# A change to a kernel

A Trainium2 kernel in raw Bass. Each change is traced through the code before it is run; then its result is given, and at the end why.

## The inputs

From the reference program:

~~~python
kernel_name = 'mk_gnn_resnorm_d1_gnn_r8_fc685f'
_drawn_inputs = setup_inputs
def setup_inputs(seed: int=0):
    np.random.seed(seed)
    _w = jnp.asarray
    def _rec_inputs():
        import jax
        import jax.numpy as jnp
        _gk = jax.random.key(seed)
        x = -8.776e-05 + 1 * jax.random.normal(jax.random.fold_in(_gk, 1), (6250, 512), jnp.float32)
        src = jax.random.randint(jax.random.fold_in(_gk, 2), (100000,), 0, 6250, jnp.int32)
        dst = jax.random.randint(jax.random.fold_in(_gk, 3), (100000,), 0, 6250, jnp.int32)
        _o = jnp.argsort(dst, stable=True)
        src = src[_o]
        dst = dst[_o]
        return (x, src, dst)
    x, src, dst = _rec_inputs()
    def _L0_gnn_setup():
        import jax, jax.numpy as jnp
        import numpy as np
        N_NODES = 1250
        N_EDGES = 20000
        D_IN = 512
        D_HID = 1024
        key = jax.random.key(seed)
        ks = jax.random.split(key, 8)
        feat = jax.random.normal(ks[0], (N_NODES, D_IN), dtype=jnp.float32)
        W1 = jax.random.normal(ks[1], (D_IN, D_HID), dtype=jnp.float32) * (1.0 / np.sqrt(D_IN))
        b1 = jnp.zeros((D_HID,), dtype=jnp.float32)
        W2 = jax.random.normal(ks[2], (D_HID, D_IN), dtype=jnp.float32) * (1.0 / np.sqrt(D_HID))
        b2 = jnp.zeros((D_IN,), dtype=jnp.float32)
        eps = jnp.zeros((1,), dtype=jnp.float32)
        src = jax.random.randint(ks[3], (N_EDGES,), 0, N_NODES, dtype=jnp.int32)
        dst = jax.random.randint(ks[4], (N_EDGES,), 0, N_NODES, dtype=jnp.int32)
        return {'feat': feat, 'W1': W1, 'b1': b1, 'W2': W2, 'b2': b2, 'eps': eps, 'src': src, 'dst': dst}
    _L0_gnn_all = _L0_gnn_setup()
    _L0_gnn_in = {k: v for k, v in _L0_gnn_all.items() if k in ('W1', 'b1', 'W2', 'b2', 'eps')}
    del _L0_gnn_all
    return {'x': x, 'src': src, 'dst': dst, 'L0_gnn_W1': _L0_gnn_in['W1'], 'L0_gnn_b1': _L0_gnn_in['b1'], 'L0_gnn_W2': _L0_gnn_in['W2'], 'L0_gnn_b2': _L0_gnn_in['b2'], 'L0_gnn_eps': _L0_gnn_in['eps']}
def setup_inputs(seed=0):
    import zlib
    import numpy as np
    out = dict(_drawn_inputs(seed))
    spreads = {'L0_gnn_b1': (0.0, 0.392), 'L0_gnn_b2': (0.0, 0.27)}
    factors = {}
    for name, (base, spread) in spreads.items():
        noise = np.random.default_rng([zlib.crc32(name.encode()), seed]).standard_normal(out[name].shape)
        drawn = base * np.exp(spread * noise) if base else spread * noise
        out[name] = jnp.asarray(drawn.astype(out[name].dtype))
    for name, factor in factors.items():
        out[name] = (out[name] * factor).astype(out[name].dtype)
    return out
~~~

## The kernel

This version passes the check below. Parts that the changes do not touch are left out, as marked.

~~~python
from contextlib import ExitStack
import concourse.bass as bass
from concourse import mybir
F32 = mybir.dt.float32
F32R = mybir.dt.float32r
I32 = mybir.dt.int32
ALU = mybir.AluOpType
ACT = mybir.ActivationFunctionType
AX = mybir.AxisListType
P = 128
N = 6250
E = 100000
D = 512
HID = 1024
TN = 125
TILES = N // TN
GROUPS = TILES // 2
SLOTS = 16
WIN = SLOTS * P
AHEAD = 3
TC = D // P
HC = HID // P
HALVES = HID // D
L1_PRODUCTS = HALVES * TC * 3
L2_PRODUCTS = HC * 3
ROW = 160
RP = 125
BLK = E // (ROW * RP)
GT = 125
GTILES = E // GT
WPIECES = 8
ROOM = (0, 1, 2, 0, 1, 0, 1, 0)
LN_EPS = 1e-5
FAR = 1.0e6
assert TN * TILES == N and ROW * RP * BLK == E and GT * GTILES == E
QN = 32
QUARTERS = 4
QSPAN = QN * (E // N)
FIRST = (0, 3, 7, 11)
LAST = (4, 8, 12, 15)
SLACK = 128
AT = tuple(sum(LAST[r] - FIRST[r] + 1 for r in range(q)) for q in range(QUARTERS))
PLACES = AT[3] + LAST[3] - FIRST[3] + 1
BOUNDS = TILES * QUARTERS
BHALF = BOUNDS // 2
FRONT = -1
BACK = SLOTS
HALF = TILES // 2
SHARED = 4
MARGIN = 16
SCAN = MARGIN + HALF + 1
BATCHES = ((0, 3, 7, 11), (4, 8, 12, 13), (1, 5, 9, 14), (2, 6, 10, 15))
SUMS = (((0, 0), (1, 3), (2, 7), (3, 11), (0, 3), (1, 7), (2, 11), (3, BACK)),
        ((0, 4), (1, 4), (2, 8), (3, 12), (0, FRONT), (1, 8), (2, 12), (3, 13)),
        ((0, 1), (1, 5), (2, 9), (3, 14)),
        ((0, 2), (1, 6), (2, 10), (3, 15)))
NB = len(BATCHES)
assert sorted(k for b in BATCHES for k in b) == list(range(SLOTS))
assert (sorted(qk for b in SUMS for qk in b if qk[1] not in (FRONT, BACK))
        == [(q, k) for q in range(QUARTERS) for k in range(FIRST[q], LAST[q] + 1)])
L1_SHARE = (13, 11, 0, 0)
L2_SHARE = (0, 0, 12, 12)
UNTIL_TURN = 4
L1_UNTIL_TURN = 16
L2_UNTIL_TURN = 4
assert sum(L1_SHARE) == L1_PRODUCTS and sum(L2_SHARE) == L2_PRODUCTS
BESIDE = ((1, "w", 4), (1, "x", 0), (3, "w", 5), (4, "x", 1), (4, "w", 6), (5, "w", 7),
          (6, "x", 2), (7, "x", 3))
ROWS_AFTER = 8
FIRST_GATHERS = 2
EARLY = 36
PAIRS_AFTER = 2
PREP_BELOW = 2
PREP_ROWIDX = PREP_BELOW + 1
PREP_TABLES = PREP_ROWIDX + 2
PREP_BOUNDARY = PREP_TABLES + 3 + 4
CONSTS = 10
SHARED_ROWS = 9
def build(nc, x, src, dst, W1, b1, W2, b2, eps, out):
    neigh = nc.dram_tensor("neigh", (N, D), F32, kind="Internal").ap()
    one_pair = nc.dram_tensor("one_pair", (TILES + AHEAD, 2 * WIN), I32, kind="Internal").ap()
    pairs = nc.dram_tensor("pairs", (E + WIN, 2), I32, kind="Internal").ap()
    with ExitStack() as ctx:
        def sb(name, shape, dt):
            return ctx.enter_context(nc.sbuf_tensor(name, shape, dt))
        def pb(name, shape):
            return ctx.enter_context(nc.psum_tensor(name, shape, F32))
        def sem(name):
            return ctx.enter_context(nc.semaphore(name))
        w1 = [sb(f"w1_{s}", [P, TC, HID], F32R) for s in ("hi", "lo")]
        w2 = [sb(f"w2_{s}", [P, HC, D], F32R) for s in ("hi", "lo")]
        raw = sb("raw", [P, 2, SLOTS, D], F32)
        shared = sb("shared", [P, SHARED, D], F32)
        onehot = sb("onehot", [P, 2, PLACES, QN], F32)
        onehot_shared = sb("onehot_shared", [P, 4, 2, QN], F32)
        place_shared = sb("place_shared", [P, TILES + AHEAD, 2], F32)
        edge_shared = sb("edge_shared", [P, SHARED], I32)
        pair_shared = sb("pair_shared", [P, SHARED, 2], I32)
        dst_shared = sb("dst_shared", [P, SHARED], F32)
        far = sb("far", [P, 1], F32)
        xt = sb("xt", [P, 4, D], F32)
        rst = sb("rst", [P, 2, D], F32)
        rstT = [sb(f"rstT_{s}", [P, TC, TN], F32R) for s in ("hi", "lo")]
        late = sb("late", [P, 2, HID], F32)
        hT = [sb(f"hT_{s}", [P, HC, TN], F32R) for s in ("hi", "lo")]
        z = late[:, 0, :].rearrange("p (f d) -> p f d", f=2)
        hb = late[:, 1, :]
        b2b = sb("b2b", [P, D], F32)
        b1b = sb("b1b", [P, HID], F32)
        onepe = sb("onepe", [P, 2], F32)
        epsln = sb("epsln", [P, 1], F32)
        ident = sb("ident", [P, P], F32)
        iota_row = sb("iota_row", [P, P], F32)
        iota_col = sb("iota_col", [P, 1], F32)
        first_node = sb("first_node", [P, TILES + AHEAD], F32)
        all_ones = sb("all_ones", [P, P], F32)
        ones = all_ones[:, 0:1]
        beyond = sb("beyond", [SLOTS, P, 2], I32)
        win = sb("win", [P, 4, 2 * P], I32)
        winf = sb("winf", [P, 2, P], F32)
        idx = sb("idx", [P, 4, SLOTS], I32)
        idx_first = sb("idx_first", [P, FIRST_GATHERS], I32)
        place = sb("place", [P, 4, SLOTS], F32)
        moments = sb("moments", [P, 2, 6], F32)
        moments_last = sb("moments_last", [P, 2, 6], F32)
        meanvar = sb("meanvar", [P, 2, 2], F32)
        std = sb("std", [P, 2], F32)
        rstd = sb("rstd", [P, 2], F32)
        shift = sb("shift", [P, 2], F32)
        lastf = sb("lastf", [P, BLK], F32)
        boundary = sb("boundary", [P, 8], F32)
        rowidx = sb("rowidx", [P, 2], I32)
        start = sb("start", [1, TILES + AHEAD], I32)
        verdict = sb("verdict", [P, 8], F32)
        flag = sb("flag", [1, 1], I32)
        gone = sb("gone", [1, 1], F32)
        rooms = (late[:, 0, :], late[:, 1, :], rst[:, :, :].rearrange("p i d -> p (i d)"))
        wstage = [rooms[ROOM[q]] for q in range(WPIECES)]
        xroom = xt[0:RP, :, :].rearrange("p s d -> p (s d)")
        dsti = xroom[:, 0:BLK * (ROW + 1)].bitcast(I32).rearrange("p (b j) -> p b j", b=BLK)
        falls = xroom[:, 2 * D:2 * D + BLK * ROW]
        before = raw[:, :, :, :].rearrange("p i s d -> p (i s d)")
        node = before[0:TILES, 4 * D:4 * D + 2 * WIN].bitcast(I32)
        zeros = before[:, 12 * D:12 * D + 2 * WIN]
        other = before[:, SLOTS * D:2 * SLOTS * D]
        below = other[:, 7 * D:7 * D + BLK * BOUNDS].rearrange("p (b n) -> p b n", b=BLK)
        rowcmp = other[:, 11 * D:11 * D + 2 * ROW].rearrange("p (h j) -> p h j", h=2)
        bound_node = other[:, 12 * D:12 * D + BOUNDS]
        rowdst = other[:, 13 * D:13 * D + 2 * ROW].bitcast(I32).rearrange("p (h j) -> p h j", h=2)
        srci = other[0:RP, 3 * D:3 * D + BLK * ROW].bitcast(I32).rearrange("p (b j) -> p b j", b=BLK)
        parts = ((0, 3, 5 * D), (3, BLK, 9 * D))
        both = [other[0:RP, at:at + 2 * (c1 - c0) * ROW].bitcast(I32) for c0, c1, at in parts]
        hot_room = onehot[0:1, 1, :, :].rearrange("p k n -> p (k n)")
        away = hot_room[:, 0:TILES * (QUARTERS + 1)]
        middle = hot_room[:, 256:256 + TILES * (QUARTERS + 1)]
        early = shared[:, 1, 0:EARLY].bitcast(I32)
        under = shared[:, 1, 64:64 + 2 * EARLY].rearrange("p (t j) -> p t j", t=2)
        tally = shared[:, 1, 160:162]
        spare = shared[:, 2:4, :].rearrange("p c d -> p (c d)")
        by_chunk = "p (h s t) -> p h s t"
        boundf = spare[0:1, 0:BOUNDS + 4]
        firstf = spare[0:1, 208:208 + TILES]
        scan = [spare[0:1, at:at + SHARED * SCAN].rearrange(by_chunk, h=2, s=2) for at in (260, 430)]
        origin = spare[0:1, 600:600 + SHARED * (HALF + 1)].rearrange(by_chunk, h=2, s=2)
        shift_at = spare[0:1, 704:704 + SHARED * (HALF + 2)].rearrange(by_chunk, h=2, s=2)
        jump = spare[0:1, 812:812 + SHARED * (HALF + 1)]
        passed, jumped = (shared[:, 0, i * P:i * P + SHARED * (HALF + 1)] for i in range(2))
        same, copies, earlier, lower = (before[0:GT, 21 * D + i * P:21 * D + i * P + GT] for i in range(4))
        acc = [pb(f"acc{i}", [P, D]) for i in range(2)]
        tables = pb("tables", [P, D])
        columns = tables[:, D - P:D]
        turned = pb("turned", [P, TC, P])
        hp = [pb(f"hp{i}", [P, D]) for i in range(HALVES)]
        y = pb("y", [P, D])
        b2p = pb("b2p", [P, D])
        y_last = (y[:, 0:D // 2], hp[0][:, 0:D // 2])
        s_iota = sem("s_iota")
        s_const = sem("s_const")
        s_small = sem("s_small")
        s_b1 = sem("s_b1")
        s_b2 = sem("s_b2")
        s_b2p = sem("s_b2p")
        s_dst = sem("s_dst")
        s_src = sem("s_src")
        s_pairs = sem("s_pairs")
        s_beyond = sem("s_beyond")
        s_pad = sem("s_pad")
        s_prep = sem("s_prep")
        s_prep_pe = sem("s_prep_pe")
        s_rowdst = sem("s_rowdst")
        s_start0 = sem("s_start0")
        s_bound = sem("s_bound")
        s_start = sem("s_start")
        s_over = sem("s_over")
        s_over_pe = sem("s_over_pe")
        s_edge_shared = sem("s_edge_shared")
        s_pair_shared = sem("s_pair_shared")
        s_dst_shared = sem("s_dst_shared")
        s_place_shared = sem("s_place_shared")
        s_hot_shared = sem("s_hot_shared")
        s_shared = [sem(f"s_shared{h}") for h in range(2)]
        s_whole = sem("s_whole")
        s_first_idx = sem("s_first_idx")
        s_first_win = sem("s_first_win")
        s_second_win = sem("s_second_win")
        s_early = sem("s_early")
        s_tally = sem("s_tally")
        s_tally_pe = sem("s_tally_pe")
        s_second = sem("s_second")
        s_flag = sem("s_flag")
        s_wload = [sem(f"s_wload{q}") for q in range(WPIECES)]
        s_whi = sem("s_whi")
        s_wlo = sem("s_wlo")
        s_win = [sem(f"s_win{i}") for i in range(4)]
        s_winf = sem("s_winf")
        s_go = sem("s_go")
        s_winT = sem("s_winT")
        s_idx = sem("s_idx")
        s_place = sem("s_place")
        s_onehot = sem("s_onehot")
        s_columns = sem("s_columns")
        s_gather = [[sem(f"s_gather{i}_{b}") for b in range(NB)] for i in range(2)]
        s_seg = sem("s_seg")
        s_x = [sem(f"s_x{i}") for i in range(4)]
        s_rst = sem("s_rst")
        s_turn = sem("s_turn")
        s_rhi = sem("s_rhi")
        s_rlo = sem("s_rlo")
        s_mm1 = sem("s_mm1")
        s_hb = sem("s_hb")
        s_hturn = sem("s_hturn")
        s_hhi = sem("s_hhi")
        s_hlo = sem("s_hlo")
        s_y = sem("s_y")
        s_double = sem("s_double")
        s_z = sem("s_z")
        s_mom = sem("s_mom")
        s_mv = sem("s_mv")
        s_std = sem("s_std")
        s_rstd = sem("s_rstd")
        s_shift = sem("s_shift")
        s_norm = sem("s_norm")
        s_norm_last = sem("s_norm_last")
        s_store = [sem(f"s_store{i}") for i in range(2)]
        g_dve = sem("g_dve")
        g_pool = sem("g_pool")
        g_zero = sem("g_zero")
        g_table = sem("g_table")
        g_edge = sem("g_edge")
        g_got = sem("g_got")
        g_pe = sem("g_pe")
        g_put = sem("g_put")
        g_step = sem("g_step")
        g_win = sem("g_win")
        g_winf = sem("g_winf")
        g_winT = sem("g_winT")
# ... lines 257 to 260 left out
        def wait_apart(eng, signal, value):
            value = value if type(value) is int else eng.to_reg(value)
            eng.wait_ge(s_flag, 1)
            eng.wait_ge(signal, value)
        def weights(q):
            if q < TC:
                return [w[:, q, :] for w in w1]
            j = 2 * (q - TC)
            return [w[:, j:j + 2, :].rearrange("p c n -> p (c n)") for w in w2]
        def left_before(q):
            return max(i for i in range(q) if ROOM[i] == ROOM[q]) + 1
        def run_groups(group):
            for g in range(3):
                group(g, 2 * g % 4, 2 * g // 4)
            def pair(it):
                group(2 * it + 1, 2, it)
                group(2 * it + 2, 0, it + 1)
            return pair
        @block.sync
        def _(sp):
# ... lines 281 to 295 left out
            def load_weights(q):
                if q < TC:
                    sp.dma_start(wstage[q], W1[q * P:(q + 1) * P, :]).then_inc(s_wload[q], 16)
                else:
                    j = 2 * (q - TC)
                    sp.dma_start(wstage[q].rearrange("p (c n) -> p c n", c=2),
                                 W2[j * P:(j + 2) * P, :].rearrange("(c p) n -> p c n", p=P)
                                 ).then_inc(s_wload[q], 16)
# ... lines 304 to 321 left out
            def in_two(move, tile_rows, room, signal):
                for r0, r1 in ((0, 112), (112, TN)):
                    move(tile_rows, room, r0, r1, signal)
            def load_rows(t, room, r0, r1, signal):
                sp.dma_start(room[r0:r1, :], x[bass.ds(t * TN + r0, r1 - r0), :]).then_inc(signal, 16)
            def store_rows(t, room, r0, r1, signal):
                sp.dma_start(out[bass.ds(t * TN + r0, r1 - r0), :], room[r0:r1, :]).then_inc(signal, 16)
            def load_x(t, slot):
                in_two(load_rows, t, xt[:, slot, :], s_x[slot])
            def main(window_of):
                def load_window(t, slot):
                    sp.dma_start(win[0:SLOTS, slot, :], window_of(t)).then_inc(s_win[slot], 16)
                def load_rest():
                    for steps, load, which in BESIDE:
                        sp.wait_ge(s_seg, steps)
                        if load == "x":
                            load_x(which, which)
                        else:
                            sp.wait_ge(s_wlo, left_before(which))
                            load_weights(which)
                    sp.dma_start(b2b[:, :], b2.partition_broadcast(P)).then_inc(s_b2, 16)
# ... lines 343 to 346 left out
                def group(g, res, lap):
# ... lines 348 to 358 left out
                    for f in range(2):
                        F = T0 - 4 + f
# ... lines 361 to 364 left out
                def store(F, f):
                    in_two(store_rows, F, z[:, f, :], s_store[f])
# ... lines 367 to 379 left out
            def window_of_edges(t):
                at = sp.value_load(start[0:1, bass.ds(t, 1)], min_val=0, max_val=E)
                return pairs[bass.ds(at, WIN), :].rearrange("(k p) s -> k (p s)", p=P)
            def window_of_nodes(t):
                return one_pair[bass.ds(t, 1), :].rearrange("a (k c) -> (a k) c", c=2 * P)
# ... lines 385 to 404 left out
        def _(pool):
# ... lines 406 to 415 left out
            def gather(table, i, k, slot, signal):
                pool.indirect_dma_start(
                    out=raw[:, i, k, :], out_offset=None, in_=table[:, :],
                    in_offset=bass.IndirectOffsetOnAxis(ap=idx[:, slot, k:k + 1], axis=0)).then_inc(signal, 16)
            pool.wait_ge(s_first_idx, 16 * FIRST_GATHERS)
            for c, k in enumerate(BATCHES[0][:FIRST_GATHERS]):
                pool.indirect_dma_start(
                    out=raw[:, 0, k, :], out_offset=None, in_=x[:, :],
# ... lines 424 to 427 left out
            for b in range(NB):
                for k in BATCHES[b][FIRST_GATHERS if b == 0 else 0:]:
                    if done == ROWS_AFTER:
                        pool.wait_ge(s_prep, PREP_ROWIDX)
# ... lines 432 to 441 left out
            for b in range(NB):
                if b == PAIRS_AFTER:
                    pool.wait_ge(s_pad, 48)
                    pool.wait_ge(s_edge_shared, 1)
                    for c in range(SHARED):
                        pool.indirect_dma_start(
                            out=pair_shared[:, c, :], out_offset=None, in_=pairs[:, :],
                            in_offset=bass.IndirectOffsetOnAxis(ap=edge_shared[:, c:c + 1], axis=0)
                            ).then_inc(s_pair_shared, 16)
                for k in BATCHES[b]:
                    gather(x, 1, k, 1, s_gather[1][b])
            def main(table):
                def group(g, res, lap):
                    T0 = 2 * g
                    for i in range(2):
                        T = T0 + i
                        if type(T) is int and T < 2:
                            continue
                        wait_apart(pool, s_idx, T + 1)
                        wait_apart(pool, s_seg, NB * (T - 1))
                        for b in range(NB):
                            for k in BATCHES[b]:
                                gather(table, i, k, (res + i) % 4, s_gather[i][b])
                pool.wait_ge(s_pair_shared, 16 * SHARED)
# ... lines 466 to 475 left out
            with pool.If(general > 0):
                for i in range(2):
                    for b in range(NB):
                        pool.wait_ge(s_gather[i][b], 16 * len(BATCHES[b]))
                node_pair = node.rearrange("t (e s) -> t e s", s=2)
                pool.memset(node_pair[:, :, 0], 0).then_inc(g_pool, 1)
# ... lines 482 to 522 left out
        def _(act):
            def cut_weights(q):
                act.wait_ge(s_wload[q], 16)
                act.activation(weights(q)[0], wstage[q], ACT.Copy).then_inc(s_whi, 1)
            def rst_hi(T):
                act.wait_ge(s_turn, T + 1)
                if not (type(T) is int and T == 0):
                    act.wait_ge(s_mm1, HALVES * T)
                act.activation(rstT[0][:, :, :], turned[:, :, 0:TN], ACT.Copy).then_inc(s_rhi, 1)
            def h_hi(T, n):
                act.wait_ge(s_hturn, HALVES * T + n + 1)
                if not (type(T) is int and T == 0):
                    act.wait_ge(s_y, T)
                act.activation(hT[0][:, n * TC:(n + 1) * TC, :], turned[:, :, 0:TN],
                               ACT.Relu).then_inc(s_hhi, 1)
            def root(F, f):
                act.wait_ge(s_mv, F + 1)
                act.activation(std[0:TN, f:f + 1], meanvar[0:TN, f, 1:2], ACT.Sqrt,
                               bias=epsln[0:TN, 0:1]).then_inc(s_std, 1)
            def normalise(F, f):
                act.wait_ge(s_shift, F + 1)
                act.activation(z[0:TN, f, :], z[0:TN, f, :], ACT.Identity, bias=shift[0:TN, f:f + 1],
                               scale=rstd[0:TN, f:f + 1]).then_inc(s_norm, 1)
            def window_f32(T, slot, lap, first=False):
                if first:
                    act.wait_ge((s_first_win, s_second_win)[T], 32)
                else:
                    act.wait_ge(s_win[slot], 16 * lap + (16 if slot > 1 else 0))
                if not (type(T) is int and T == 0):
                    act.wait_ge(s_winT, T)
                planes = "k (s p) -> k s p" if first else "k (p s) -> k s p"
                act.activation(winf[0:SLOTS, :, :], win[0:SLOTS, slot, :].rearrange(planes, s=2),
                               ACT.Copy).then_inc(s_winf, 1)
            def hidden(T):
                for n in range(HALVES):
                    h_hi(T, n)
            def norm(F, f):
                root(F, f)
                normalise(F, f)
# ... lines 562 to 587 left out
            def group(g, res, lap):
                for i in range(2):
                    tile(2 * g + i, res + i, lap, i)
            with nc.allow_non_contiguous_dma(reason="an edge a partition"):
                for c, k in enumerate(BATCHES[0][:FIRST_GATHERS]):
                    act.dma_start(idx_first[:, c:c + 1], src[k * P:(k + 1) * P].rearrange("(p a) -> p a", a=1)
                                  ).then_inc(s_first_idx, 16)
# ... lines 595 to 616 left out
            def link(ins):
                count[0] += 1
                ins.then_inc(s_prep, 1)
                dve.wait_ge(s_prep, count[0])
# ... lines 621 to 629 left out
            def cut_weights(q):
                dve.wait_ge(s_whi, q + 1)
                hi, lo = weights(q)
                dve.tensor_tensor(lo, wstage[q], hi.bitcast(F32), ALU.subtract).then_inc(s_wlo, 1)
            def window_tables(T, slot):
                dve.wait_ge(s_winT, T + 1)
                dve.tensor_copy(idx[:, slot, :], tables[:, 0:SLOTS]).then_inc(s_idx, 1)
                dve.tensor_scalar(place[:, slot, :], tables[:, SLOTS:2 * SLOTS],
                                  first_node[:, bass.ds(T, 1)], None, ALU.subtract).then_inc(s_place, 1)
            def one_hot(i, slot, q, signal, row=iota_row):
                n = LAST[q] - FIRST[q] + 1
                shape = [P, n, QN]
                dve.tensor_tensor(onehot[:, i, AT[q]:AT[q] + n, :],
                                  row[:, q * QN:(q + 1) * QN].unsqueeze(1).to_broadcast(shape),
                                  place[:, slot, FIRST[q]:FIRST[q] + n].unsqueeze(2).to_broadcast(shape),
                                  ALU.is_equal).then_inc(signal, 1)
            def one_hots(T, i, slot, first=False):
                dve.wait_ge(s_place, T + 1)
                if type(T) is int and T == 2:
                    dve.tensor_copy(columns, iota_row[:, :]).then_inc(s_columns, 1)
                    dve.wait_ge(s_columns, 1)
                if not first:
                    dve.wait_ge(s_seg, NB * (T - 1))
                for q in range(QUARTERS):
                    one_hot(i, slot, q, s_onehot, iota_row if first else columns)
            def one_hots_shared(T, slot):
                dve.wait_ge(s_place_shared, SHARED)
                shape = [P, 2, QN]
                dve.tensor_tensor(onehot_shared[:, slot, :, :],
                                  iota_row[:, :].rearrange("p (q n) -> p q n", n=QN)[:, 0:QUARTERS:QUARTERS - 1, :],
                                  place_shared[:, bass.ds(T, 1), :].rearrange("p t s -> p (t s)").unsqueeze(2).to_broadcast(shape),
                                  ALU.is_equal).then_inc(s_hot_shared, 1)
# ... lines 662 to 725 left out
            def bound_of(first, n, step=QUARTERS):
                return bass.AP(boundf.tensor, boundf.offset + first, [boundf.ap[0], (step, n)])
# ... lines 728 to 760 left out
            def over(ins):
                steps[0] += 1
                ins.then_inc(s_over, 1)
                dve.wait_ge(s_over, steps[0])
# ... lines 765 to 774 left out
            def find_shared_edges():
                count = SHARED * (HALF + 1)
                dve.wait_ge(s_over_pe, 1)
                over(dve.tensor_scalar(passed, y[:, 0:count], iota_col[:, 0:1], None, ALU.is_le))
                over(dve.tensor_tensor(jumped, passed, b2p[:, 0:count], ALU.mult))
                over(dve.tensor_reduce(dst_shared[:, :], jumped.rearrange("p (c t) -> p c t", c=SHARED), AX.X, ALU.add))
                dve.tensor_scalar(edge_shared[:, :], dst_shared[:, :], iota_col[:, 0:1], None,
                                  ALU.add).then_inc(s_edge_shared, 1)
# ... lines 783 to 828 left out
            def make_rst(T, i, slot, lap, first):
                if type(T) is int and T < 2:
                    dve.wait_ge(s_whole, T + 1)
                else:
                    dve.wait_ge(s_seg, NB * (T + 1))
                dve.wait_ge(s_x[slot], 32 * lap + 32)
                if type(T) is int and T == 0:
                    dve.wait_ge(s_wlo, ROOM.index(2) + 1)
                if not first:
                    dve.wait_ge(s_turn, T - 1)
                dve.scalar_tensor_tensor(out=rst[0:TN, i, :], in0=xt[0:TN, slot, :], scalar=onepe[0:TN, 1:2],
                                         in1=acc[i][0:TN, :], op0=ALU.mult, op1=ALU.add).then_inc(s_rst, 1)
            def rst_lo(T):
                dve.wait_ge(s_rhi, T + 1)
                dve.tensor_tensor(rstT[1][:, :, :], turned[:, :, 0:TN], rstT[0][:, :, :].bitcast(F32),
                                  ALU.subtract).then_inc(s_rlo, 1)
            def add_bias(T, n):
                dve.wait_ge(s_mm1, HALVES * T + n + 1)
                if type(T) is int and T == 0:
                    dve.wait_ge(s_wlo, WPIECES)
                    dve.wait_ge(s_b1, 16)
                else:
                    dve.wait_ge(s_hturn, HALVES * (T - 1) + n + 1)
                cols = slice(n * D, (n + 1) * D)
                dve.tensor_tensor(hb[0:TN, cols], hp[n][0:TN, :], b1b[0:TN, cols], ALU.add).then_inc(s_hb, 1)
            def h_lo(T, n):
                dve.wait_ge(s_hhi, HALVES * T + n + 1)
                chunks = slice(n * TC, (n + 1) * TC)
                dve.scalar_tensor_tensor(out=hT[1][:, chunks, :], in0=turned[:, :, 0:TN], scalar=0.0,
                                         in1=hT[0][:, chunks, :].bitcast(F32), op0=ALU.max,
                                         op1=ALU.subtract).then_inc(s_hlo, 1)
            def double_x(F, slot):
                dve.wait_ge(s_rst, F + 1)
                if type(F) is int and F == 0:
                    dve.wait_ge(s_b2p, 1)
                dve.scalar_tensor_tensor(out=xt[0:TN, slot, :], in0=xt[0:TN, slot, :], scalar=2.0,
                                         in1=b2p[0:TN, :], op0=ALU.mult, op1=ALU.add).then_inc(s_double, 1)
            def residuals(F, f, slot, stores):
                dve.wait_ge(s_double, F + 1)
                if stores is not None:
                    dve.wait_ge(s_store[f], stores)
                wait_apart(dve, s_y, F + 1)
                dve.tensor_tensor(z[0:TN, f, :], xt[0:TN, slot, :], y[0:TN, :], ALU.add).then_inc(s_z, 1)
            def take_moments(F, f):
                dve.wait_ge(s_z, F + 1)
                dve.bn_stats(moments[0:TN, f, :], z[0:TN, f, :]).then_inc(s_mom, 1)
                wait_apart(dve, s_mom, F + 1)
                dve.bn_aggr(meanvar[0:TN, f, :], moments[0:TN, f, :]).then_inc(s_mv, 1)
            def scale_shift(F, f):
                dve.wait_ge(s_std, F + 1)
                dve.reciprocal(rstd[0:TN, f:f + 1], std[0:TN, f:f + 1]).then_inc(s_rstd, 1)
                dve.wait_ge(s_rstd, F + 1)
                dve.scalar_tensor_tensor(out=shift[0:TN, f:f + 1], in0=meanvar[0:TN, f, 0:1], scalar=-1.0,
                                         in1=rstd[0:TN, f:f + 1], op0=ALU.mult,
                                         op1=ALU.mult).then_inc(s_shift, 1)
            def place_shared_edges():
                dve.wait_ge(s_edge_shared, 1)
                dve.wait_ge(s_pair_shared, 16 * SHARED)
                dve.tensor_scalar(dst_shared[:, :], pair_shared[:, :, 1], far[:, 0:1], None,
                                  ALU.add).then_inc(s_dst_shared, 1)
                dve.wait_ge(s_dst_shared, 1)
                for c in range(SHARED):
                    tiles = slice(0, HALF) if c < 2 else slice(HALF, TILES + AHEAD)
                    dve.tensor_scalar(place_shared[:, tiles, c % 2], first_node[:, tiles], dst_shared[:, c:c + 1], -1.0,
                                      ALU.subtract, ALU.mult).then_inc(s_place_shared, 1)
            def norm(F, f, slot, stores):
                residuals(F, f, slot, stores)
                take_moments(F, f)
                scale_shift(F, f)
# ... lines 898 to 946 left out
            def group(g, res, lap):
                for i in range(2):
                    tile(g, 2 * g + i, res + i, lap, i)
# ... lines 950 to 979 left out
        def _(pe):
            def window_T(T, first=False):
                if first:
                    pe.wait_ge(s_winf, T + 1)
                else:
                    wait_apart(pe, s_place, T)
                    wait_apart(pe, s_winf, T + 1)
                for s in range(2):
                    mm = pe.transpose(tables[:, s * SLOTS:(s + 1) * SLOTS], winf[0:SLOTS, s, :],
                                      ident[0:SLOTS, 0:SLOTS])
                mm.then_inc(s_winT, 1)
# ... lines 991 to 1036 left out
            def rst_T(T, i):
                pe.wait_ge(s_rst, T + 1)
                if type(T) is int and T == 1:
                    pe.wait_ge(s_rlo, 1)
                if not (type(T) is int and T == 0):
                    pe.wait_ge(s_hlo, HALVES * T)
                for c in range(TC):
                    mm = pe.transpose(turned[:, c, 0:TN], rst[0:TN, i, c * P:(c + 1) * P],
                                      ident[0:TN, 0:TN])
                mm.then_inc(s_turn, 1)
            def hidden_T(T, n):
                pe.wait_ge(s_hb, HALVES * T + n + 1)
                if n == 1:
                    pe.wait_ge(s_hlo, HALVES * T + 1)
                for c in range(TC):
                    j = n * TC + c
                    mm = pe.transpose(turned[:, c, 0:TN], hb[0:TN, j * P:(j + 1) * P],
                                      ident[0:TN, 0:TN])
                mm.then_inc(s_hturn, 1)
# ... lines 1056 to 1085 left out
            def take(work, n):
                for _ in range(n):
                    next(work, None)
            order = [qk for b in SUMS for qk in b]
            def add(i, slot, half, q, k, pairs_of_tile):
                of_q = [qk for qk in pairs_of_tile if qk[0] == q]
                if k in (FRONT, BACK):
                    side = 0 if k == FRONT else 1
                    hot, rows = onehot_shared[:, slot, side, :], shared[:, 2 * half + side, :]
                else:
                    hot, rows = onehot[:, i, AT[q] + k - FIRST[q], :], raw[:, i, k, :]
                return pe.matmul(acc[i][q * QN:(q + 1) * QN, :], hot, rows,
                                 start=((q, k) == of_q[0]), stop=((q, k) == of_q[-1]))
            def sums(i, b, slot, half):
                for q, k in SUMS[b]:
                    mm = add(i, slot, half, q, k, order)
                mm.then_inc(s_seg, 1)
            late_order = [qk for qk in order if qk[1] not in (FRONT, BACK)] + [(0, FRONT), (3, BACK)]
            def sums_before_shared(i, b):
                for q, k in SUMS[b]:
                    if k not in (FRONT, BACK):
                        mm = add(i, i, 0, q, k, late_order)
                mm.then_inc(s_seg, 1)
            def sums_of_shared(T):
                pe.wait_ge(s_hot_shared, T + 1)
                for q, k in ((0, FRONT), (3, BACK)):
                    mm = add(T, T, 0, q, k, late_order)
                mm.then_inc(s_whole, 1)
            def first_group():
                for i in range(2):
                    pe.wait_ge(s_onehot, QUARTERS * (i + 1))
                    for b in range(NB):
                        pe.wait_ge(s_gather[i][b], 16 * len(BATCHES[b]))
                        sums_before_shared(i, b)
                        if i == 0 and b > 1:
                            window_T(b)
                pe.wait_ge(s_shared[0], 32)
                for T in range(2):
                    sums_of_shared(T)
                rst_T(0, 0)
            def without_sums(T, turn_next):
                one, two = layer1(T), layer2(T)
                take(one, L1_UNTIL_TURN)
                hidden_T(T, 0)
                take(one, L1_PRODUCTS)
                take(two, L2_UNTIL_TURN)
                hidden_T(T, 1)
                if turn_next:
                    take(two, L2_PRODUCTS // 2)
                    rst_T(T + 1, (T + 1) % 2)
                take(two, L2_PRODUCTS)
            def tile(g, T, i, slot, half):
# ... lines 1138 to 1147 left out
                for b in range(NB):
                    pe.wait_ge(s_gather[i][b], 16 * len(BATCHES[b]) * (g + 1))
                    sums(i, b, slot, half)
                    if b == 1:
# ... lines 1152 to 1166 left out
            def group(g, res, lap, halves):
                for i in range(2):
                    tile(g, 2 * g + i, i, res + i, halves[i])
            def pair_of_groups(it, h):
                group(2 * it + 1, 2, it, (h, h))
                group(2 * it + 2, 0, it + 1, (h, h))
# ... lines 1173 to 1183 left out
            def layer2_by_columns(T, chunks):
                for n in range(2):
                    if chunks[0] == 0:
                        pe.wait_ge(s_z if n == 0 else s_hb, T if n == 0 else HALVES * T + 1)
                    for j in chunks:
                        if j % TC == 0 and n == 0:
                            pe.wait_ge(s_hlo, HALVES * T + j // TC + 1)
                        for a, b in ((0, 0), (0, 1), (1, 0)):
                            mm = pe.matmul(y_last[n][0:TN, :], hT[a][:, j, :], w2[b][:, j, n * D // 2:(n + 1) * D // 2],
                                           start=(j == 0 and a + b == 0), stop=(j == HC - 1 and a == 1))
                    if chunks[-1] == HC - 1:
                        mm.then_inc(s_y, 1)
            T = TILES - 1
# ... lines 1197 to 1204 left out
_INS = ['x', 'src', 'dst', 'L0_gnn_W1', 'L0_gnn_b1', 'L0_gnn_W2', 'L0_gnn_b2', 'L0_gnn_eps']
def kernel(**inputs):
# ... lines 1207 to 1211 left out
    for name in _INS:
        a = _np.ascontiguousarray(inputs[name])
        arrays[f"in_{name}_dram"] = a
        args.append(nc.dram_tensor(f"in_{name}_dram", a.shape, mybir.dt.from_np(a.dtype), kind="ExternalInput").ap())
    args.append(nc.dram_tensor("out_dram", (N, D), F32, kind="ExternalOutput").ap())
# ... lines 1217 to 1220 left out
~~~

## The check

Each version is built for the chip and then run in the instruction-level simulator with its race detector on. The run must end, and the outputs must be finite and agree with the reference within bounds. A version can fail by a data race, a semaphore race, a deadlock, NaN or inf, wrong values, a read of memory that it has not written, or a refusal by the build. The simulator fills memory that was never written with NaN and refuses most reads of bytes that still belong to an earlier tile.

## Change 1, to the kernel above

~~~diff
--- before.py
+++ after.py
@@ -49,11 +49,12 @@
 SHARED = 4
 MARGIN = 16
 SCAN = MARGIN + HALF + 1
-BATCHES = ((0, 3, 7, 11), (4, 8, 12, 13), (1, 5, 9, 14), (2, 6, 10, 15))
-SUMS = (((0, 0), (1, 3), (2, 7), (3, 11), (0, 3), (1, 7), (2, 11), (3, BACK)),
-        ((0, 4), (1, 4), (2, 8), (3, 12), (0, FRONT), (1, 8), (2, 12), (3, 13)),
-        ((0, 1), (1, 5), (2, 9), (3, 14)),
-        ((0, 2), (1, 6), (2, 10), (3, 15)))
+BATCHES = ((0, 3, 7, 11, 4, 8), (12, 13, 1, 2), (9, 14, 5, 6), (10, 15))
+SUMS = (((0, 0), (1, 3), (2, 7), (3, 11), (0, 3), (1, 7), (2, 11), (3, BACK), (0, 4), (1, 4), (2, 8),
+         (0, FRONT), (1, 8)),
+        ((2, 12), (3, 12), (0, 1), (3, 13), (0, 2)),
+        ((2, 9), (3, 14), (1, 5), (1, 6)),
+        ((2, 10), (3, 15)))
 NB = len(BATCHES)
 assert sorted(k for b in BATCHES for k in b) == list(range(SLOTS))
 assert (sorted(qk for b in SUMS for qk in b if qk[1] not in (FRONT, BACK))
~~~

### Trace

1. The diff has one hunk. `BATCHES` changes from 4+4+4+4 slots to 6+4+4+2. `SUMS` changes from 8+8+4+4 products to 13+5+4+2. Touched: the order of gathers into `raw[:, i, k, :]`, the counts of `s_gather[i][b]` (96, 64, 64, 32 per lap), the matmul order into `acc[i]` quadrants, and what each `s_seg` step stands for. `NB` stays 4.

2. Do the build asserts hold? The batches 0,3,7,11,4,8 | 12,13,1,2 | 9,14,5,6 | 10,15 give all 16 slots once. Products: q0 has k 0,3,4,1,2; q1 has 3,7,4,8,5,6; q2 has 7,11,8,12,9,10; q3 has 11,12,13,14,15. These are exactly the ranges of `FIRST` to `LAST`, with FRONT and BACK once each.

3. Does any product read a slot that its batch has not brought? Batch 0 reads 0,3,7,11,4,8. Batch 1 reads 12,1,13,2. Batch 2 reads 9,14,5,6. Batch 3 reads 10,15. Every slot belongs to the batch just waited for.

4. Do the counts match? `gather(...)` increments by 16, and PE waits `16 * len(BATCHES[b]) * (g + 1)`. For g=0, b=0 that is 96 from six gathers; `FIRST_GATHERS` takes 0 and 3, still the head of batch 0, and the loop slices off those two. That those two increment `s_gather[0][0]` lies in left-out lines, but their batch is unchanged. For g=1, tile 2: 192, 128, 128, 64. For g=24: 2400, 1600, 1600, 800. The Pool's branch also uses `len(BATCHES[b])`.

5. Can a gather overwrite rows still being read? `wait_apart(pool, s_seg, NB * (T - 1))` asks for 4 at T=2, all of tile 0, and 192 at T=49, all of tile 47. It precedes every batch, so the order inside a tile is irrelevant, and lap counts cannot mix.

6. Startup scratch in `raw[:, 1]`: `srci` covers slots 3-4, `both` 5-6 and 9-10, `below` 7-8, `rowcmp` 11, `bound_node` 12, `rowdst` 13. Old tile-1 order was 0,3,7,11,4,8,12,13, then the `s_pad` and `s_edge_shared` waits. New order is the same eight, then 1 and 2, then the waits, then 9,14,5,6,10,15. Only slots 1 and 2 move ahead of the waits. Does scratch sit there? `other` has none below 3*D. `zeros` spans 12*D to 20*D and so covers them, but also tile-0 slots 12-15 and tile-1 slots 0 and 3, which were already gathered early. Its users are left out; the printed general branch first waits for all gathers. Slots 5, 6, 9 and 10 remain behind `pool.wait_ge(s_pad, 48)`.

7. `done == ROWS_AFTER` comes after eight tile-0 gathers: the same eight as before. It now falls inside batch 1, so `s_seg` 2 also needs `s_prep` 3. Can that close a cycle? `BESIDE` waits for 1, 3, 4, 5, 6 and 7; the `s_gather` wait of step 1 needs only six gathers before that wait. Step 3 already depended on `s_prep` 3. In tile 1 the ten gathers of batches 0 and 1 all precede the `PAIRS_AFTER` wait, so steps 5 and 6 gain no new dependency on it. No printed preparation step waits for `s_seg` 2.

8. Does an `s_seg` step promise less to `load_rest`? Cumulative new slot sets contain the old ones at every step: 6 against 4, 10 against 8, 14 against 12. The releases of `xt` and weight rooms are no earlier in dependency.

9. PSUM flags: `start` and `stop` come from `order`, per quadrant. In q0, (0,0) starts and (0,2) stops; q1 runs (1,3) to (1,6), q2 (2,7) to (2,10), q3 (3,11) to (3,15). The Trainium skill (PSUM page) limits a clear to the bank × written quadrants, so four groups in one bank stay independent. In `late_order`, (0,FRONT) and (3,BACK) come last, matching `sums_of_shared`. No batch is empty for `sums_before_shared`, so `mm` is always bound.

10. FRONT moves from batch 1 to batch 0. Is its data awaited? One instruction writes both sides of `onehot_shared[:, slot]`, and `s_shared[0]` at 32 covers both chunks in the first group. BACK was already in batch 0, so the same signals were needed by then. The waits at the head of `tile` are left out (`tile`, `main`, `group` in part) and are not guessed at.

11. Values: the same products are summed in another fp32 order, a rounding difference only.

12. Forecast: the check should be met. The riskiest new accesses are the early tile-1 gathers into slots 1 and 2, closed by `other` being carved from 3*D upward; for FRONT, it is the shared signal with BACK. What remains open is in unseen lines.

Verdict before the run: it passes the check (chance of passing: 87 in 100).

### Result

The version passed the check.

## Why change 1 passed

A near version failed with a data race:

~~~text
RaceCondition: Single-core race (core 0)
WRITE(raw) without proper synchronization with prior op READ(raw) that updates s_pad to 16, but this WRITE only waited on s_pad >= 0. Both are SDMA packets (numbered per (queue, engine) ring, over the whole run, in the order their producers registered them): prior is packets on HWDGE queue of SP (qSPDynamicHW) engines 0,1,2,3,4 (#13 on engine 0); current is packets on SWDGE queue 0 (qPoolDynamic) engines 0,1,2,3,4,5,6,7,8,9,10,11,12,13,14,15 (#27 on engine 0): different DMA queues, and nothing but a waited semaphore orders packets across queues. Remedy: wait the earlier DMA's semaphore before  [cut]
[cut]
~~~

From that version to this one:

~~~diff
--- before.py
+++ after.py
@@ -50,9 +50,9 @@
 MARGIN = 16
 SCAN = MARGIN + HALF + 1
-BATCHES = ((0, 3, 7, 11, 4, 8), (12, 13, 1, 5), (9, 14, 2, 6), (10, 15))
+BATCHES = ((0, 3, 7, 11, 4, 8), (12, 13, 1, 2), (9, 14, 5, 6), (10, 15))
 SUMS = (((0, 0), (1, 3), (2, 7), (3, 11), (0, 3), (1, 7), (2, 11), (3, BACK), (0, 4), (1, 4), (2, 8),
          (0, FRONT), (1, 8)),
-        ((2, 12), (3, 12), (0, 1), (1, 5), (3, 13)),
-        ((2, 9), (3, 14), (0, 2), (1, 6)),
+        ((2, 12), (3, 12), (0, 1), (3, 13), (0, 2)),
+        ((2, 9), (3, 14), (1, 5), (1, 6)),
         ((2, 10), (3, 15)))
 NB = len(BATCHES)
~~~

The easiest break is a tile-1 gather landing on preparation scratch. In `raw[:, 1]`, `parts` puts `both` at 5*D (960 words, slots 5 and 6) and at 9*D (640 words, slots 9 and 10). The first-group loop gathers `BATCHES[0]` and `BATCHES[1]` before `if b == PAIRS_AFTER:` reaches `pool.wait_ge(s_pad, 48)`.

With (12, 13, 1, 2) in second place, slots 5, 6, 9 and 10 all come after that wait. Slots 1 and 2 come before it, but no view carved from `other` starts below 3*D.

The near version had (12, 13, 1, 5) there, so slot 5 was gathered early. Its message fits that: the Pool DMA's WRITE of `raw` "only waited on s_pad >= 0", against an SP DMA's READ. The message names no slot; slot 5 of tile 1 is the likely one, as slots 5 and 2 are exactly what the differing lines exchange across the wait. Five engines also fit the 125 partitions of `both`, by the DMA page's divisor rule.

The deciding rule, from the message and the DMA page: only a waited completion semaphore orders DMAs on different queues. No chip run is shown.

The trace in hindsight. The forecast was right. Step 6 decided it: "Slots 5, 6, 9 and 10 remain behind" the `s_pad` wait. The recount agrees: 24 products, waits of 96, 64, 64 and 32 per lap, 2400, 1600, 1600 and 800 at the last group, and slot sets of 6, 10 and 14 that contain the old 4, 8 and 12. Step 4 left the first two increments open, step 6 the users of `zeros`, step 7 part of the `done` loop, and step 10 the head of `tile`. The pass settles these doubts for the checker's run: no race on slots 1 and 2, no cycle at `s_seg` 2, and FRONT's data ready. The general branch is not shown to have run.

To carry over. When the order of gathers changes, map each destination slot moved ahead of a semaphore wait against every scratch view carved from the same buffer, and check that no DMA guarded by that wait still reads it.
